# A change to a kernel

A Trainium2 kernel in raw Bass. Each change is traced through the code before it is run; then its result is given, and at the end why.

## The inputs

The reference program's inputs, by name, type and shape:

~~~text
L0_attn_hidden_states: float32 [2, 1024, 128]
L0_attn_ln_w: float32 [128]
L0_attn_ln_b: float32 [128]
L0_attn_in_proj_w: float32 [128, 512]
L0_attn_in_proj_b: float32 [512]
L0_attn_conv_w: float32 [256, 4]
L0_attn_conv_b: float32 [256]
L0_attn_x_proj_w: float32 [256, 96]
L0_attn_dt_proj_w: float32 [64, 256]
L0_attn_dt_proj_b: float32 [256]
L0_attn_A_log: float32 [256, 16]
L0_attn_D: float32 [256]
L0_attn_out_proj_w: float32 [256, 128]
L0_attn_out_proj_b: float32 [128]
L0_ffn_w1_w: float32 [512, 128]
L0_ffn_w1_s: float32 [512]
L0_ffn_w2_w: float32 [512, 128]
L0_ffn_w2_s: float32 [512]
L0_ffn_h1_w: float32 [512, 512]
L0_ffn_h1_s: float32 [512]
L0_ffn_h2_w: float32 [512, 512]
L0_ffn_h2_s: float32 [512]
L0_ffn_w3_w: float32 [128, 512]
L0_ffn_w3_s: float32 [128]
L1_attn_w_qkv: float32 [3072, 128]
L1_attn_w_out: float32 [128, 1024]
L1_attn_b_out: float32 [128]
L1_ffn_input_ids: int32 [2, 64]
L1_ffn_gate_w: float32 [16, 128]
L1_ffn_gate_b: float32 [16]
L1_ffn_w13: float32 [16, 128, 128]
L1_ffn_w2: float32 [16, 128, 64]
L1_ffn_w13_s: float32 [128, 128]
L1_ffn_w2_s: float32 [128, 64]
~~~

## The kernel

This version passes the check below. Parts that the changes do not touch are left out, as marked.

~~~python
from contextlib import ExitStack
import concourse.bass as bass
from concourse import mybir
F32 = mybir.dt.float32
F32R = mybir.dt.float32r
BF16 = mybir.dt.bfloat16
U32 = mybir.dt.uint32
ALU = mybir.AluOpType
ACT = mybir.ActivationFunctionType
AX = mybir.AxisListType
P = 128
BATCH = 2
SEQ = 1024
TOK = BATCH * SEQ
CH = 512
NCH = TOK // CH
EPS = 1e-5
BIG = 1e30
HID = 512
KH = HID // P
E_IN = 256
EB = E_IN // P
STATES = 16
RANK = 64
TAPS = 4
EXPERTS = 16
INTER = 64
TOPK = 4
PAIRS = EXPERTS // 2
ROUTE_SCALE = 2.5
HEADS = 16
HD = 64
SCALE = HD ** -0.5
Z_THRESH = 1.5
BLK = SEQ // P
class Lane:
    def __init__(self, name, engine, done):
        self.name, self.engine, self.done = name, engine, done
        self.count, self.seen = 0, {}
    def after(self, *marks):
        for source, value in marks:
            if self.seen.get(source.name, 0) < value:
                self.engine.wait_ge(source.done, value)
                self.seen[source.name] = value
        return self.engine
    def mark(self, instruction, step=1):
        instruction.then_inc(self.done, step)
        self.count += step
        return (self, self.count)
class Loads:
    def __init__(self, name, done):
        self.name, self.done, self.count = name, done, 0
    def start(self, engine, dst, src):
        engine.dma_start(dst, src).then_inc(self.done, 16)
        self.count += 16
    def all(self):
        return (self, self.count)
class Ring:
    def __init__(self, tiles):
        self.tiles, self.free, self.turn = tiles, [[] for _ in tiles], -1
    def next(self):
        self.turn += 1
        i = self.turn % len(self.tiles)
        return self.tiles[i], self.free[i], i
class Core:
    pass
def barrier(c):
    lanes = (c.pe, c.act, c.dve, c.pool)
    for lane in (*lanes, c.sp):
        lane.after(*[(other, other.count) for other in lanes if other.count])
def layernorm(c, src, src_ready, dst, scratch, banks, w=None, b=None):
    pe, act, dve = c.pe, c.act, c.dve
    cols = [slice(ch * CH, (ch + 1) * CH) for ch in range(NCH)]
    mean_ps, var_ps = banks[:NCH], banks[NCH:2 * NCH]
    centred, ready = [], []
    for ch in range(NCH):
        mean_done = pe.mark(pe.after(src_ready[ch]).matmul(
            mean_ps[ch], c.mean_mat[:], src[:, cols[ch]], start=True, stop=True))
        centred.append(dve.mark(dve.after(mean_done, src_ready[ch]).tensor_tensor(
            dst[:, cols[ch]], src[:, cols[ch]], mean_ps[ch], ALU.subtract)))
    squared = [act.mark(act.after(centred[ch]).activation(
        scratch[:, cols[ch]], dst[:, cols[ch]], ACT.Square)) for ch in range(NCH)]
    for ch in range(NCH):
        var_done = pe.mark(pe.after(squared[ch]).matmul(
            var_ps[ch], c.mean_mat[:], scratch[:, cols[ch]], start=True, stop=True))
        std_done = act.mark(act.after(var_done).activation(
            scratch[:, cols[ch]], var_ps[ch], ACT.Sqrt, bias=c.eps[:, 0:1]))
        inv_done = dve.mark(dve.after(std_done).reciprocal(scratch[:, cols[ch]], scratch[:, cols[ch]]))
        done = dve.mark(dve.after(inv_done).tensor_tensor(
            dst[:, cols[ch]], dst[:, cols[ch]], scratch[:, cols[ch]], ALU.mult))
        if w is not None:
            done = dve.mark(dve.after(done).tensor_scalar(
                dst[:, cols[ch]], dst[:, cols[ch]], w, b, ALU.mult, ALU.add))
        ready.append(done)
    return ready
def ffn(nc, c, t):
    pe, act, dve = c.pe, c.act, c.dve
    with ExitStack() as mem:
        def sb(name, shape, dt=F32):
            return mem.enter_context(nc.sbuf_tensor(f"{name}_{t}", shape, dt))
        xn = sb("ffn_xn", [P, TOK])
        scratch = sb("ffn_scratch", [P, TOK])
        silu = Ring([sb(f"ffn_silu{i}", [P, CH]) for i in range(4)])
        hid = [[sb(f"ffn_hid{layer}{j}", [P, KH, CH]) for j in range(2)] for layer in range(3)]
        hid_free = [[[], []] for _ in range(3)]
        banks = [mem.enter_context(nc.psum_tensor(f"ffn_ps{i}_{t}", [P, CH], F32))[:] for i in range(8)]
        xn_ready = layernorm(c, c.x, c.x_ready, xn, scratch, banks)
        ring = Ring(banks)
        for i in range(8):
            ring.free[i] = [xn_ready[-1]]
        pe.after(c.ffn_loads.all())
        act.after(c.ffn_loads.all())
        dve.after(c.ffn_loads.all(), c.half_s3_ready)
        for first in range(0, NCH, 2):
            ready = [[None] * KH for _ in range(2)]
            for m in range(KH):
                for j in range(2):
# ... lines 118 to 121 left out
                    gate_done = pe.mark(pe.after(xn_ready[ch], *gate_free).matmul(
                        gate_ps, c.w1[:, m * P:(m + 1) * P], rhs, start=True, stop=True))
                    up_done = pe.mark(pe.after(*up_free).matmul(
                        up_ps, c.w2[:, m * P:(m + 1) * P], rhs, start=True, stop=True))
                    silu_sb, silu_free, si = silu.next()
                    silu_done = act.mark(act.after(gate_done, *silu_free).activation(
                        silu_sb[:], gate_ps, ACT.Silu, scale=c.s1[:, m:m + 1]))
                    ring.free[gi] = [silu_done]
                    ready[j][m] = dve.mark(dve.after(up_done, silu_done, *hid_free[0][j]).scalar_tensor_tensor(
                        hid[0][j][:, m, :], up_ps, c.s2[:, m:m + 1], silu_sb[:], ALU.mult, ALU.mult))
                    ring.free[ui] = silu.free[si] = [ready[j][m]]
            for layer, (w, s) in enumerate(((c.h1, c.sh1), (c.h2, c.sh2))):
                following = [[None] * KH for _ in range(2)]
                for m in range(KH):
                    for j in range(2):
# ... lines 137 to 143 left out
                        following[j][m] = act.mark(act.after(layer_done, *hid_free[layer + 1][j]).activation(
                            hid[layer + 1][j][:, m, :], ps, ACT.Gelu, scale=s[:, m:m + 1]))
                        ring.free[i] = [following[j][m]]
                        if m == KH - 1:
                            hid_free[layer][j] = [layer_done]
                ready = following
            for j in range(2):
# ... lines 151 to 159 left out
                c.x_ready[ch] = dve.mark(dve.after(out_done).scalar_tensor_tensor(
                    c.x[:, cols], ps, c.half_s3[:, 0:1], c.x[:, cols], ALU.mult, ALU.add))
                ring.free[i] = [c.x_ready[ch]]
        barrier(c)
def mamba(nc, c):
    pe, act, dve, pool = c.pe, c.act, c.dve, c.pool
    with ExitStack() as mem:
        def sb(name, shape, dt=F32):
            return mem.enter_context(nc.sbuf_tensor(name, shape, dt))
        res = sb("mb_res", [P, TOK])
        hs = sb("mb_hs", [P, TOK])
        neg_a = sb("mb_neg_a", [P, EB, STATES])
        conv_in = sb("mb_conv_in", [P, EB, TAPS - 1 + SEQ])
        gate = sb("mb_gate", [P, EB, SEQ])
        xs = sb("mb_xs", [P, EB, SEQ])
        dt = sb("mb_dt", [P, EB, SEQ])
        dtx = sb("mb_dtx", [P, EB, SEQ])
        low_rank = sb("mb_low_rank", [RANK, SEQ])
        bc = sb("mb_bc", [RANK, SEQ], F32R)
        e_neg = sb("mb_e_neg", [P, SEQ])
        log1p = sb("mb_log1p", [P, SEQ])
        d_a = Ring([sb(f"mb_d_a{i}", [P, SEQ]) for i in range(3)])
        d_bx = Ring([sb(f"mb_d_bx{i}", [P, SEQ]) for i in range(3)])
        state = Ring([sb(f"mb_state{i}", [P, SEQ]) for i in range(3)])
        hc = Ring([sb(f"mb_hc{i}", [P, SEQ]) for i in range(3)])
        c_sb = Ring([sb(f"mb_c{i}", [P, SEQ]) for i in range(2)])
        scratch = d_a.tiles
        pieces = [mem.enter_context(nc.psum_tensor(f"mb_ps{i}", [P, 2 * CH], F32)) for i in range(4)]
        halves = [p[:, h * CH:(h + 1) * CH] for p in pieces for h in range(2)]
        norm_scratch = sb("mb_norm_scratch", [P, TOK])
        res_ready = layernorm(c, c.x, c.x_ready, res, norm_scratch, halves)
        barrier(c)
        hs_ready = layernorm(c, res, res_ready, hs, norm_scratch, halves, c.ln_w[:, 0:1], c.ln_b[:, 0:1])
        barrier(c)
        exp_a = act.mark(act.after(c.mamba_loads.all()).activation(neg_a[:], c.a_log[:], ACT.Exp))
        a_ready = dve.mark(dve.after(exp_a).tensor_scalar(neg_a[:], neg_a[:], -1.0, None, ALU.mult))
        pad_ready = dve.mark(dve.engine.memset(conv_in[:, :, 0:TAPS - 1], 0.0))
        pe.after(c.mamba_loads.all())
        dve.after(c.mamba_loads.all())
        for b in range(BATCH):
            ring = Ring(pieces)
            for i in range(4):
                ring.free[i] = [(dve, dve.count)]
            tok = [slice(b * SEQ + h * CH, b * SEQ + (h + 1) * CH) for h in range(2)]
            half = [slice(h * CH, (h + 1) * CH) for h in range(2)]
            proj_ready = []
            for m in range(2 * EB):
                ps, free, i = ring.next()
                pe.after(*free)
                for h in range(2):
                    mm = pe.after(hs_ready[2 * b + h]).matmul(
                        ps[:, half[h]], c.in_w[:, m * P:(m + 1) * P], hs[:, tok[h]], start=True, stop=True)
                proj_done = pe.mark(mm)
                if m < EB:
                    dst, func = conv_in[:, m, TAPS - 1:], ACT.Identity
                else:
                    dst, func = gate[:, m - EB, :], ACT.Sigmoid
                proj_ready.append(act.mark(act.after(proj_done, (dve, dve.count)).activation(
                    dst, ps[:], func, bias=c.in_b[:, m:m + 1])))
                ring.free[i] = [proj_ready[-1]]
            xs_ready = []
            for eb in range(EB):
                done = dve.mark(dve.after(proj_ready[eb], pad_ready).tensor_scalar(
                    xs[:, eb, :], conv_in[:, eb, 0:SEQ], c.conv_w[:, eb, 0:1], c.conv_b[:, eb:eb + 1],
                    ALU.mult, ALU.add))
                for k in range(1, TAPS):
                    done = dve.mark(dve.after(done).scalar_tensor_tensor(
                        xs[:, eb, :], conv_in[:, eb, k:k + SEQ], c.conv_w[:, eb, k:k + 1], xs[:, eb, :],
                        ALU.mult, ALU.add))
                xs_ready.append(act.mark(act.after(done).activation(xs[:, eb, :], xs[:, eb, :], ACT.Silu)))
            ps, free, i = ring.next()
# ... lines 231 to 278 left out
            def add_to_y(hc_i, hc_tile, eb, n, hc_ready):
                pe.after(hc_ready)
                if n == 0:
                    pe.after((dve, b_free[0][1]))
                for h in range(2):
                    mm = pe.engine.matmul(y_ps[eb][:, half[h]], c.ident[:], hc_tile[:, half[h]],
                                          start=(n == 0), stop=(n == STATES - 1))
                hc.free[hc_i] = [pe.mark(mm)]
                return hc.free[hc_i][0]
            for n in range(STATES):
# ... lines 289 to 313 left out
                for eb in range(EB):
# ... lines 315 to 317 left out
                    scan_done = dve.mark(dve.after(decay_done, input_done, *free).tensor_tensor_scan(
                        s_tile[:], a_tile[:], x_tile[:], 0.0, ALU.mult, ALU.add))
                    d_a.free[ai] = d_bx.free[xi] = [scan_done]
                    h_tile, free, hi = hc.next()
                    hc_done = pool.mark(pool.after(scan_done, c_ready, *free).tensor_tensor(
                        h_tile[:], s_tile[:], c_tile[:], ALU.mult))
                    state.free[si] = [hc_done]
                    c_sb.free[ci] = [hc_done]
                    pending.append((hi, h_tile, eb, n, hc_done))
                    if len(pending) > 2:
                        add_to_y(*pending.pop(0))
# ... lines 329 to 331 left out
            for eb in range(EB):
                skip = dve.mark(dve.after(y_done).scalar_tensor_tensor(
                    dtx[:, eb, :], xs[:, eb, :], c.d_skip[:, eb:eb + 1], y_ps[eb][:], ALU.mult, ALU.add))
                y_ready.append(dve.mark(dve.after(skip, proj_ready[EB + eb]).tensor_tensor(
                    dtx[:, eb, :], dtx[:, eb, :], gate[:, eb, :], ALU.mult)))
            pe.after(*b_free)
            for h in range(2):
# ... lines 339 to 342 left out
            for h in range(2):
                with_res = dve.mark(dve.after(out_done).scalar_tensor_tensor(
                    res[:, tok[h]], b_ps[:, half[h]], c.out_b[:, 0:1], res[:, tok[h]], ALU.add, ALU.add))
                c.x_ready[2 * b + h] = dve.mark(dve.after(with_res).tensor_tensor(
                    c.x[:, tok[h]], c.x[:, tok[h]], res[:, tok[h]], ALU.add))
        barrier(c)
def moe(nc, c, t):
    pe, act, dve = c.pe, c.act, c.dve
    tiles = TOK // P
    with ExitStack() as mem:
        def sb(name, shape, dt=F32):
            return mem.enter_context(nc.sbuf_tensor(f"{name}_{t}", shape, dt))
        xn = sb("moe_xn", [P, TOK])
        scratch = sb("moe_scratch", [P, TOK])
        scores = sb("moe_scores", [P, tiles, EXPERTS])
        biased = sb("moe_biased", [P, tiles, EXPERTS])
        top = sb("moe_top", [P, tiles, 8])
        top_at = sb("moe_top_at", [P, tiles, 8], U32)
        top_f = sb("moe_top_f", [P, tiles, TOPK])
        hits = sb("moe_hits", [P, tiles, EXPERTS, TOPK])
        comb = sb("moe_comb", [P, tiles, EXPERTS])
        total = sb("moe_total", [P, tiles])
        comb_t = sb("moe_comb_t", [EXPERTS, TOK])
        silu = Ring([sb(f"moe_silu{i}", [P, CH]) for i in range(3)])
        prod = Ring([sb(f"moe_prod{i}", [P, CH]) for i in range(3)])
        hid = [sb(f"moe_hid{j}", [P, PAIRS + 1, CH]) for j in range(2)]
        hid_free = [[], []]
        banks = [mem.enter_context(nc.psum_tensor(f"moe_ps{i}_{t}", [P, CH], F32))[:] for i in range(8)]
        xn_ready = layernorm(c, c.x, c.x_ready, xn, scratch, banks)
        pe.after(c.moe_loads.all())
        dve.after(c.moe_loads.all())
        gate_ps = banks[0][:, 0:tiles * EXPERTS]
        pe.after(*xn_ready)
        for i in range(tiles):
            mm = pe.engine.matmul(gate_ps[:, i * EXPERTS:(i + 1) * EXPERTS], xn[:, i * P:(i + 1) * P],
                                  c.gate_w[:], start=True, stop=True)
        logits_done = pe.mark(mm)
        flat = scores[:].rearrange("p t e -> p (t e)")
        scores_done = act.mark(act.after(logits_done).activation(flat, gate_ps, ACT.Sigmoid))
        biased_done = dve.mark(dve.after(scores_done).tensor_tensor(
            biased[:].rearrange("p t e -> p (t e)"), flat, c.gate_b[:], ALU.add))
        dve.after(biased_done)
        for i in range(tiles):
            found = dve.mark(dve.engine.max(top[:, i, :], biased[:, i, :]))
        dve.after(found)
        for i in range(tiles):
            found = dve.mark(dve.engine.max_index(top_at[:, i, :], top[:, i, :], biased[:, i, :]))
        as_float = dve.mark(dve.after(found).tensor_copy(top_f[:], top_at[:, :, 0:TOPK]))
        compared = dve.mark(dve.after(as_float).tensor_tensor(
            hits[:], c.expert_no[:].rearrange("p (a e k) -> p a e k", a=1, k=1).to_broadcast([P, tiles, EXPERTS, TOPK]),
            top_f[:].rearrange("p t (a k) -> p t a k", a=1).to_broadcast([P, tiles, EXPERTS, TOPK]),
            ALU.is_equal))
        chosen = dve.mark(dve.after(compared).tensor_reduce(comb[:], hits[:], AX.X, ALU.add))
# ... lines 396 to 414 left out
        def experts_in(ch):
            rhs = xn[:, ch * CH:(ch + 1) * CH]
            ready = []
            for p in range(PAIRS + 1):
                shared = p == PAIRS
                M = INTER if shared else P
# ... lines 421 to 446 left out
        def experts_out(ch, ready):
            cols = slice(ch * CH, (ch + 1) * CH)
            ps, free, i = ring.next()
            pe.after(*free)
            for p in range(PAIRS):
                pe.after(ready[p]).matmul(ps, c.experts_w2[:, p, :], hid[ch % 2][:, p, :], start=(p == 0), stop=False)
            out_done = pe.mark(pe.after(ready[PAIRS]).matmul(
                ps, c.shared_w2[:], hid[ch % 2][0:INTER, PAIRS, :], start=False, stop=True))
            hid_free[ch % 2] = [out_done]
            c.x_ready[ch] = dve.mark(dve.after(out_done).tensor_tensor(c.x[:, cols], c.x[:, cols], ps, ALU.add))
            ring.free[i] = [c.x_ready[ch]]
        ready = None
        for ch in range(NCH):
            following = experts_in(ch)
            if ready is not None:
                experts_out(ch - 1, ready)
            ready = following
        experts_out(NCH - 1, ready)
        barrier(c)
def attention(nc, c):
    pe, act, dve, pool = c.pe, c.act, c.dve, c.pool
    NH = BATCH * HEADS
    with ExitStack() as mem:
        def sb(name, shape, dt=F32, where=mem):
            return where.enter_context(nc.sbuf_tensor(name, shape, dt))
        w_qk = sb("at_w_qk", [P, 2, HEADS, HD])
        wv_hi = sb("at_wv_hi", [P, HEADS * HD], F32R)
        wv_lo = sb("at_wv_lo", [P, HEADS * HD], F32R)
        head_w = [(sb(f"at_head_w_hi{i}", [P, 2, 2, HD], F32R), sb(f"at_head_w_lo{i}", [P, 2, 2, HD], F32R))
                  for i in range(2)]
        head_w_free = [[], []]
        xn_hi = sb("at_xn_hi", [P, TOK], F32R)
        xn_lo = sb("at_xn_lo", [P, TOK], F32R)
        with ExitStack() as early:
            wv_raw = sb("at_wv_raw", [P, HEADS * HD], where=early)
            xn = sb("at_xn", [P, TOK], where=early)
            scratch = sb("at_scratch", [P, TOK], where=early)
            banks = [early.enter_context(nc.psum_tensor(f"at_nps{i}", [P, CH], F32))[:] for i in range(8)]
            c.sp.after(c.ffn_loads.all(), c.mamba_loads.all())
            c.attn_loads.start(nc.sync, w_qk[:].rearrange("p a h d -> p (a h d)"), c.w_qkv_dram[:, 0:2 * HEADS * HD])
            c.attn_loads.start(nc.sync, wv_raw[:], c.w_qkv_dram[:, 2 * HEADS * HD:])
            xn_ready = layernorm(c, c.x, c.x_ready, xn, scratch, banks)
            w_rounded = act.mark(act.after(c.attn_loads.all()).activation(wv_hi[:], wv_raw[:], ACT.Copy))
            pool.mark(pool.after(w_rounded).tensor_tensor(wv_lo[:], wv_raw[:], wv_hi[:].bitcast(F32), ALU.subtract))
            for ch in range(NCH):
                cols = slice(ch * CH, (ch + 1) * CH)
                rounded = act.mark(act.after(xn_ready[ch]).activation(xn_hi[:, cols], xn[:, cols], ACT.Copy))
                dve.mark(dve.after(rounded).tensor_tensor(
                    xn_lo[:, cols], xn[:, cols], xn_hi[:, cols].bitcast(F32), ALU.subtract))
            barrier(c)
        SLOTS = 3
        K1 = [sb(f"at_k1_{i}", [P, SEQ], F32R) for i in range(SLOTS)]
        K2 = [sb(f"at_k2_{i}", [HD + BLK, SEQ], F32R) for i in range(SLOTS)]
        Q1 = [sb(f"at_q1_{i}", [P, SEQ], F32R) for i in range(SLOTS)]
        Q2 = [sb(f"at_q2_{i}", [HD + BLK, SEQ], F32R) for i in range(SLOTS)]
        slot_free = [[] for _ in range(SLOTS)]
        E = Ring([sb(f"at_e{i}", [P, SEQ]) for i in range(2)])
        V = sb("at_v", [P, BLK, HEADS // 2, 3, HD])
        mask_row = sb("at_mask_row", [P, SEQ])
        keep_diag = sb("at_keep_diag", [P, BLK, P], BF16)
        junk_exp = Ring([sb(f"at_junk_exp{i}", [P, SEQ], BF16) for i in range(2)])
        junk_diag = Ring([sb(f"at_junk_diag{i}", [P, P], BF16) for i in range(2)])
        junk_max = Ring([sb(f"at_junk_max{i}", [P, SEQ], BF16) for i in range(2)])
        pv_sb = sb("at_pv_sb", [P, SEQ])
        den = sb("at_den", [P, SEQ])
        heads_out = sb("at_heads_out", [P, SEQ])
        small = {k: [sb(f"at_{k}{i}", [P, BLK]) for i in range(SLOTS)] for k in
                 ("neg_diag", "sums", "diag", "dev", "dev2", "keep", "mask_col", "row_max", "shift")}
        ones_col = {k: [sb(f"at_{k}{i}", [P, 1]) for i in range(SLOTS)] for k in
                    ("row_sum", "neg_mean", "sq_sum", "limit", "varies")}
        a_ps, st_ps, pv_ps, misc_ps = [mem.enter_context(nc.psum_tensor(f"at_ps{i}", [P, 2 * CH], F32))
                                       for i in range(4)]
        half = [slice(h * CH, (h + 1) * CH) for h in range(2)]
        a_free, st_free, pv_free, misc_free = [], [], [], []
        v_ready = [None] * BLK
        v_free = [[] for _ in range(BLK)]
        marks = [dict() for _ in range(NH)]
        mask_row_free, keep_diag_free, pv_sb_free, out_free = [], [], [], []
        for i in range(SLOTS):
            ones_ready = dve.mark(dve.engine.memset(K2[i][HD:HD + BLK, :].bitcast(F32), 1.0))
        v_ones = pool.mark(pool.engine.memset(V[:, :, :, 1, :].rearrange("p b h d -> p (b h) d"), 1.0))
        def head_weights(h):
            hi, lo = head_w[h % 2]
            free = head_w_free[h % 2]
            for qk in range(2):
                raw = w_qk[:, qk, h % HEADS, :].rearrange("p (a d) -> p a d", a=1).to_broadcast([P, 2, HD])
                rounded = pool.mark(pool.after(*free).tensor_copy(hi[:, qk, :, :], raw))
                marks[h]["w"] = pool.mark(pool.after(rounded).tensor_tensor(
                    lo[:, qk, :, :], raw, hi[:, qk, :, :].bitcast(F32), ALU.subtract))
        def project(h, queries):
            nonlocal misc_free
            s, b = h % SLOTS, h // HEADS
            hi, lo = (w[:, 0 if queries else 1, :, :].rearrange("p a d -> p (a d)") for w in head_w[h % 2])
            both, split = (Q1, Q2) if queries else (K1, K2)
            pe.after(marks[h]["w"], *misc_free)
            for hf in range(2):
                tok = slice(b * SEQ + hf * CH, b * SEQ + (hf + 1) * CH)
                for n, (w, x) in enumerate(((hi, xn_hi), (lo, xn_hi), (hi, xn_lo))):
                    mm = pe.engine.matmul(misc_ps[:, half[hf]], w, x[:, tok], start=(n == 0), stop=(n == 2))
            done = pe.mark(mm)
            head_w_free[h % 2] = [done]
            rounded = act.mark(act.after(done, *slot_free[s]).activation(both[s][:], misc_ps[:], ACT.Copy))
            if queries:
                rest = dve.mark(dve.after(rounded, *slot_free[s]).tensor_tensor(
                    split[s][0:HD, :], misc_ps[0:HD, :], both[s][0:HD, :].bitcast(F32), ALU.subtract))
                marks[h]["q"] = [rounded, rest]
            else:
                copied = dve.mark(dve.after(rounded, *slot_free[s]).tensor_copy(
                    split[s][0:HD, :], both[s][0:HD, :].bitcast(F32)))
                rest = dve.mark(dve.after(rounded).tensor_tensor(
                    both[s][HD:P, :], misc_ps[HD:P, :], both[s][HD:P, :].bitcast(F32), ALU.subtract))
                marks[h]["k"] = [copied, rest, ones_ready]
            misc_free = [rest]
        def values(b, blk):
            nonlocal misc_free
            pe.after(*misc_free)
            tok = slice(b * SEQ + blk * P, b * SEQ + (blk + 1) * P)
            for hf in range(2):
                wcol = slice(hf * CH, (hf + 1) * CH)
                for n, (x, w) in enumerate(((xn_hi, wv_hi), (xn_lo, wv_hi), (xn_hi, wv_lo))):
                    mm = pe.engine.matmul(misc_ps[:, half[hf]], x[:, tok], w[:, wcol], start=(n == 0), stop=(n == 2))
            done = pe.mark(mm)
            act.after(done, *v_free[blk])
            for odd in range(2):
                src = misc_ps[:].rearrange("p (h two d) -> p h two d", two=2, d=HD)[:, :, odd, :]
                copied = act.mark(act.engine.activation(V[:, blk, :, 2 * odd, :], src, ACT.Copy))
            v_ready[blk] = copied
            misc_free = [copied]
        def scores_a(h, blk):
# ... lines 576 to 579 left out
            for hf in range(2):
                pe.engine.matmul(a_ps[:, half[hf]], Q1[s][:, q], K1[s][:, half[hf]], start=True, stop=False)
            for hf in range(2):
                mm = pe.engine.matmul(a_ps[:, half[hf]], Q2[s][0:HD, q], K2[s][0:HD, half[hf]], start=False, stop=True)
            done = pe.mark(mm)
            junk, free, i = junk_diag.next()
            diag_done = dve.mark(dve.after(done, *free).tensor_tensor_reduce(
                out=junk[:], in0=a_ps[:, q], in1=c.ident[:], scale=-SCALE, scalar=0.0,
                op0=ALU.mult, op1=ALU.add, accum_out=small["neg_diag"][s][:, blk:blk + 1]))
            junk_diag.free[i] = [diag_done]
            junk, free, i = junk_exp.next()
            sum_done = act.mark(act.after(diag_done, *free).activation(
                junk[:], a_ps[:], ACT.Exp, scale=SCALE, bias=small["neg_diag"][s][:, blk:blk + 1],
                accum_out=small["sums"][s][:, blk:blk + 1]))
            junk_exp.free[i] = a_free = [sum_done]
            marks[h]["sums"] = sum_done
        def statistics(h):
            nonlocal misc_free
            s = h % SLOTS
            t = {k: v[s] for k, v in small.items()} | {k: v[s] for k, v in ones_col.items()}
            done = dve.mark(dve.after(marks[h]["sums"]).reciprocal(t["diag"][:], t["sums"][:]))
            done = dve.mark(dve.after(done).tensor_reduce(t["row_sum"][:], t["diag"][:], AX.X, ALU.add))
            summed = pe.mark(pe.after(done, *misc_free).matmul(
                misc_ps[:, 0:1], c.ones[:], t["row_sum"][:], start=True, stop=True))
            done = dve.mark(dve.after(summed).tensor_scalar(t["neg_mean"][:], misc_ps[:, 0:1], -1.0 / SEQ, None, ALU.mult))
            done = dve.mark(dve.after(done).tensor_scalar(t["dev"][:], t["diag"][:], t["neg_mean"][:, 0:1], None, ALU.add))
            done = dve.mark(dve.after(done).tensor_tensor_reduce(
                out=t["dev2"][:], in0=t["dev"][:], in1=t["dev"][:], scale=1.0, scalar=0.0,
                op0=ALU.mult, op1=ALU.add, accum_out=t["sq_sum"][:, 0:1]))
            summed = pe.mark(pe.after(done).matmul(misc_ps[:, 0:1], c.ones[:], t["sq_sum"][:], start=True, stop=True))
            dve.mark(dve.after(summed).tensor_scalar(
                t["limit"][:], misc_ps[:, 0:1], Z_THRESH ** 2 / (SEQ - 1), None, ALU.mult))
            done = dve.mark(dve.engine.tensor_scalar(t["varies"][:], misc_ps[:, 0:1], 0.0, None, ALU.is_gt))
            misc_free = [done]
            done = dve.mark(dve.after(done).tensor_scalar(
                t["keep"][:], t["dev2"][:], t["limit"][:, 0:1], t["varies"][:, 0:1], ALU.is_le, ALU.mult))
            marks[h]["keep"] = done
            marks[h]["mask_col"] = dve.mark(dve.after(done).tensor_scalar(
                t["mask_col"][:], t["keep"][:], BIG, -BIG, ALU.mult, ALU.add))
            spread = pool.mark(pool.after(done, *keep_diag_free).tensor_tensor(
                keep_diag[:], c.ident[:].rearrange("p (a q) -> p a q", a=1).to_broadcast([P, BLK, P]),
                t["keep"][:].rearrange("p (k a) -> p k a", a=1).to_broadcast([P, BLK, P]), ALU.mult))
            marks[h]["keep_diag"] = spread
        def mask_rows(h):
            nonlocal misc_free, keep_diag_free
            pe.after(marks[h]["keep_diag"], *misc_free)
            for hf in range(2):
                mm = pe.engine.matmul(misc_ps[:, half[hf]], c.ones_bf[:],
                                      keep_diag[:].rearrange("p k q -> p (k q)")[:, half[hf]], start=True, stop=True)
            done = pe.mark(mm)
            keep_diag_free = [done]
            marks[h]["mask_row"] = act.mark(act.after(done, *mask_row_free).activation(
                mask_row[:], misc_ps[:], ACT.Identity, scale=BIG, bias=c.neg_big[:, 0:1]))
            misc_free = [marks[h]["mask_row"]]
        def row_max(h, blk):
            nonlocal misc_free, mask_row_free
            s = h % SLOTS
            pe.after(*misc_free)
            for hf in range(2):
                mm = pe.engine.matmul(misc_ps[:, half[hf]], Q1[s][:, blk * P:(blk + 1) * P], K1[s][:, half[hf]],
                                      start=True, stop=True)
            done = pe.mark(mm)
            junk, free, i = junk_max.next()
            marks[h]["max"] = dve.mark(dve.after(done, marks[h]["mask_row"], *free).tensor_tensor_reduce(
                out=junk[:], in0=misc_ps[:], in1=mask_row[:], scale=1.0, scalar=-3e38,
                op0=ALU.add, op1=ALU.max, accum_out=small["row_max"][s][:, blk:blk + 1]))
            junk_max.free[i] = misc_free = mask_row_free = [marks[h]["max"]]
        def shift_rows(h):
            nonlocal misc_free
            s = h % SLOTS
            done = dve.mark(dve.after(marks[h]["max"], marks[h]["mask_col"]).scalar_tensor_tensor(
                small["shift"][s][:], small["mask_col"][s][:], -1.0, small["row_max"][s][:], ALU.mult, ALU.add))
            turned = pe.mark(pe.after(done, *misc_free).transpose(misc_ps[0:BLK, 0:P], small["shift"][s][:], c.ident[:]))
            marks[h]["shift"] = dve.mark(dve.after(turned).tensor_tensor(
                Q2[s][HD:HD + BLK, :].rearrange("k (b q) -> k b q", b=BLK),
                misc_ps[0:BLK, 0:P].rearrange("k (a q) -> k a q", a=1).to_broadcast([BLK, BLK, P]),
                c.neg_blocks[0:BLK, :].rearrange("k (b q) -> k b q", b=BLK), ALU.mult))
            misc_free = [marks[h]["shift"]]
        def scores_st(h, blk):
            nonlocal st_free
            s = h % SLOTS
            keys = slice(blk * P, (blk + 1) * P)
            pe.after(marks[h]["shift"], *st_free)
            for hf in range(2):
                pe.engine.matmul(st_ps[:, half[hf]], K1[s][:, keys], Q1[s][:, half[hf]], start=True, stop=False)
            for hf in range(2):
                mm = pe.engine.matmul(st_ps[:, half[hf]], K2[s][:, keys], Q2[s][:, half[hf]], start=False, stop=True)
            done = pe.mark(mm)
            tile, free, i = E.next()
            exp_done = act.mark(act.after(done, marks[h]["mask_col"], *free).activation(
                tile[:], st_ps[:], ACT.Exp, scale=SCALE, bias=small["mask_col"][s][:, blk:blk + 1]))
            st_free = [exp_done]
            marks[h][("e", blk)] = (tile, i, exp_done)
            if blk == BLK - 1:
                slot_free[s] = [done, exp_done]
        def weigh(h, blk):
            nonlocal pv_free, pv_sb_free
            tile, i, exp_done = marks[h][("e", blk)]
            pair, odd = (h % HEADS) // 2, h % 2
            pe.after(exp_done, v_ready[blk], v_ones)
            if blk == 0:
                pe.after(*pv_free)
            lhs = V[:, blk, pair, odd:odd + 2, :]
            for hf in range(2):
                mm = pe.engine.matmul(pv_ps[:, half[hf]], lhs, tile[:, half[hf]], start=(blk == 0), stop=(blk == BLK - 1))
            done = pe.mark(mm)
            E.free[i] = [done]
            v_free[blk] = [done]
            if blk == BLK - 1:
                copied = act.mark(act.after(done, *pv_sb_free).activation(pv_sb[:], pv_ps[:], ACT.Copy))
                pv_free = [copied]
                marks[h]["pv"] = copied
        def normalise(h):
            nonlocal pv_sb_free
            odd = h % 2
            vals, dens = (slice(HD, P), slice(0, HD)) if odd else (slice(0, HD), slice(HD, P))
            done = dve.mark(dve.after(marks[h]["pv"]).tensor_scalar(den[dens, :], pv_sb[dens, :], 1.0 / BIG, None, ALU.max))
            done = dve.mark(dve.after(done).reciprocal(den[vals, :], den[dens, :]))
            done = dve.mark(dve.after(done, *out_free).tensor_tensor(
                heads_out[vals, :], pv_sb[vals, :], den[vals, :], ALU.mult))
            pv_sb_free = [done]
            marks[h]["out"] = done
        def project_out(h):
            nonlocal misc_free, out_free
            pair, b = (h % HEADS) // 2, h // HEADS
            pe.after(marks[h]["out"], marks[h - 1]["out"], *misc_free)
            for hf in range(2):
                mm = pe.engine.matmul(misc_ps[:, half[hf]], c.w_out[:, pair, :], heads_out[:, half[hf]], start=True, stop=True)
            done = pe.mark(mm)
            out_free = [done]
            cols = slice(b * SEQ, (b + 1) * SEQ)
            if pair == 0:
                added = dve.mark(dve.after(done).scalar_tensor_tensor(
                    c.x[:, cols], misc_ps[:], c.b_out[:, 0:1], c.x[:, cols], ALU.add, ALU.add))
            else:
                added = dve.mark(dve.after(done, c.x_ready[2 * b]).tensor_tensor(
                    c.x[:, cols], c.x[:, cols], misc_ps[:], ALU.add))
            misc_free = [added]
            c.x_ready[2 * b] = c.x_ready[2 * b + 1] = added
        def at(t, offset, n):
            h, k = divmod(t - offset, BLK)
            return (h, k) if 0 <= h < NH and 0 <= k < n else None
        pe.after(c.attn_out_loads.all())
        dve.after(c.attn_out_loads.all())
        for blk in range(BLK):
            values(0, blk)
        for t in range(-4, BLK * NH + 3 * BLK + 4):
            if w := at(t, 0, BLK):
                scores_a(*w)
            if w := at(t, BLK, 1):
                statistics(w[0])
            if w := at(t, BLK + 1, 1):
                mask_rows(w[0])
            if w := at(t, BLK + 2, 4):
                row_max(w[0], 2 * w[1])
            if w := at(t, 2 * BLK - 2, 1):
                shift_rows(w[0])
# ... lines 737 to 742 left out
            if w := at(t, -2, 1):
                project(w[0], True)
            if w := at(t, -1, 1):
                project(w[0], False)
# ... lines 747 to 756 left out
def build(nc, a, out, stages):
    c = Core()
    with ExitStack() as mem:
        def sb(name, shape, dt=F32):
            return mem.enter_context(nc.sbuf_tensor(name, shape, dt))
        def sem(name):
            return mem.enter_context(nc.semaphore(name))
# ... lines 764 to 777 left out
        c.mean_mat = sb("mean_mat", [P, P])
# ... lines 779 to 781 left out
        c.eps = sb("eps", [P, 1])
        c.neg_big = sb("neg_big", [P, 1])
        for ch in range(NCH):
# ... lines 785 to 787 left out
        def load(group, queue, name, shape):
            tile = sb(name, shape)
            group.start(queue, tile[:], a[name])
            return tile
# ... lines 792 to 813 left out
        with ExitStack() as before_attention:
            persistent, mem_sb = sb, before_attention
            def load_early(group, queue, name, shape):
                tile = before_attention.enter_context(nc.sbuf_tensor(name, shape, F32))
                group.start(queue, tile[:], a[name])
                return tile
# ... lines 820 to 846 left out
            c.pick = before_attention.enter_context(nc.sbuf_tensor("pick_r", [RANK, 2 * STATES], F32R))
# ... lines 848 to 861 left out
        for ch in range(NCH):
# ... lines 863 to 866 left out
        for group in (stores, c.ffn_loads, c.mamba_loads, c.moe_loads, c.attn_loads, c.attn_out_loads):
            nc.sync.wait_ge(group.done, group.count)
def laid_out(v):
    import numpy as np
    def blocks(w, k):
        return np.ascontiguousarray(w.reshape(k, P, -1).transpose(1, 0, 2))
    def cols(w, k):
        return np.ascontiguousarray(w.reshape(k, P).T)
    T = lambda w: np.ascontiguousarray(w.T)
# ... lines 876 to 880 left out
    pick = np.tile(np.eye(2 * STATES, dtype=np.float32), (2, 1))
# ... lines 882 to 886 left out
    return {
# ... lines 888 to 908 left out
        "gate_b": np.ascontiguousarray(np.broadcast_to(np.tile(v[M + "gate_b"], TOK // P), (P, TOK // P * EXPERTS))),
# ... lines 910 to 914 left out
STAGES = "fmgeah"
def kernel(**inputs):
    import numpy as np
    import concourse.bacc as bacc
    from concourse.bass_utils import run_bass_kernel_spmd
    nc = bacc.Bacc("TRN2", target_bir_lowering=False, num_devices=1)
    arrays = {k: np.ascontiguousarray(w) for k, w in laid_out({k: np.asarray(w) for k, w in inputs.items()}).items()}
    aps = {k: nc.dram_tensor(f"in_{k}", w.shape, mybir.dt.from_np(w.dtype), kind="ExternalInput").ap()
           for k, w in arrays.items()}
    out = nc.dram_tensor("out", (P, TOK), F32, kind="ExternalOutput").ap()
    build(nc, aps, out, STAGES)
    result = run_bass_kernel_spmd(nc, [{f"in_{k}": w for k, w in arrays.items()}], core_ids=[0])
    return np.ascontiguousarray(result.results[0]["out"].T).reshape(BATCH, SEQ, P)
~~~

## The check

Each version is built for the chip and then run in the instruction-level simulator with its race detector on. The run must end, and the outputs must be finite and agree with the reference within bounds. A version can fail by a data race, a semaphore race, a deadlock, NaN or inf, wrong values, a read of memory that it has not written, or a refusal by the build. The simulator fills memory that was never written with NaN and refuses most reads of bytes that still belong to an earlier tile. The race detector takes semaphore waits and drains, with what follows from them, as order. Queue order serves between TensorE's matmuls and transposes, except in the row-tile case below; on another engine it does not order a compute instruction's write after an earlier compute instruction's read, whatever the distance. It also counts as data races, when nothing orders them, two engines on one PSUM bank and 32-partition quadrant, reads included; two matmuls from different row tiles of one tiling mode into one bank and quadrant; and two Pool instructions in which different Q7 cores both read or both write the same 16 partitions, the cores being counted from each operand's start partition. A wait on an engine's compute instruction covers its earlier compute instructions. Most reads of SBUF or PSUM bytes last written under another tensor's name are refused, padding included.

## Change 1, to the kernel above

~~~diff
--- before.py
+++ after.py
@@ -72,6 +72,7 @@
     pe, act, dve = c.pe, c.act, c.dve
     cols = [slice(ch * CH, (ch + 1) * CH) for ch in range(NCH)]
     mean_ps, var_ps = banks[:NCH], banks[NCH:2 * NCH]
+    act.engine.preload_act_table_set("natural_log_exp_and_others")
     centred, ready = [], []
     for ch in range(NCH):
         mean_done = pe.mark(pe.after(src_ready[ch]).matmul(
@@ -79,15 +80,19 @@
         centred.append(dve.mark(dve.after(mean_done, src_ready[ch]).tensor_tensor(
             dst[:, cols[ch]], src[:, cols[ch]], mean_ps[ch], ALU.subtract)))
     squared = [act.mark(act.after(centred[ch]).activation(
-        scratch[:, cols[ch]], dst[:, cols[ch]], ACT.Square)) for ch in range(NCH)]
+        scratch[:, 0, cols[ch]], dst[:, cols[ch]], ACT.Square)) for ch in range(NCH)]
     for ch in range(NCH):
+        inv, sq = scratch[:, 0, cols[ch]], scratch[:, 1, cols[ch]]
         var_done = pe.mark(pe.after(squared[ch]).matmul(
-            var_ps[ch], c.mean_mat[:], scratch[:, cols[ch]], start=True, stop=True))
-        std_done = act.mark(act.after(var_done).activation(
-            scratch[:, cols[ch]], var_ps[ch], ACT.Sqrt, bias=c.eps[:, 0:1]))
-        inv_done = dve.mark(dve.after(std_done).reciprocal(scratch[:, cols[ch]], scratch[:, cols[ch]]))
-        done = dve.mark(dve.after(inv_done).tensor_tensor(
-            dst[:, cols[ch]], dst[:, cols[ch]], scratch[:, cols[ch]], ALU.mult))
+            var_ps[ch], c.mean_mat[:], scratch[:, 0, cols[ch]], start=True, stop=True))
+        log_done = act.mark(act.after(var_done).activation(inv, var_ps[ch], ACT.Ln, bias=c.eps[:, 0:1]))
+        inv_done = act.mark(act.after(log_done).activation(inv, inv, ACT.Exp, scale=-0.5))
+        inv2_done = act.mark(act.after(inv_done).activation(sq, inv, ACT.Square))
+        ratio = dve.mark(dve.after(inv2_done).scalar_tensor_tensor(
+            sq, var_ps[ch], c.eps[:, 0:1], sq, ALU.add, ALU.mult))
+        better = dve.mark(dve.after(ratio).scalar_tensor_tensor(sq, sq, 3.0, inv, ALU.subtract, ALU.mult))
+        done = dve.mark(dve.after(better).scalar_tensor_tensor(
+            dst[:, cols[ch]], dst[:, cols[ch]], -0.5, sq, ALU.mult, ALU.mult))
         if w is not None:
             done = dve.mark(dve.after(done).tensor_scalar(
                 dst[:, cols[ch]], dst[:, cols[ch]], w, b, ALU.mult, ALU.add))
@@ -99,7 +104,7 @@
         def sb(name, shape, dt=F32):
             return mem.enter_context(nc.sbuf_tensor(f"{name}_{t}", shape, dt))
         xn = sb("ffn_xn", [P, TOK])
-        scratch = sb("ffn_scratch", [P, TOK])
+        scratch = sb("ffn_scratch", [P, 2, TOK])
         silu = Ring([sb(f"ffn_silu{i}", [P, CH]) for i in range(4)])
         hid = [[sb(f"ffn_hid{layer}{j}", [P, KH, CH]) for j in range(2)] for layer in range(3)]
         hid_free = [[[], []] for _ in range(3)]
@@ -170,9 +175,9 @@
         hs = sb("mb_hs", [P, TOK])
         neg_a = sb("mb_neg_a", [P, EB, STATES])
         conv_in = sb("mb_conv_in", [P, EB, TAPS - 1 + SEQ])
-        gate = sb("mb_gate", [P, EB, SEQ])
+        gate_dt = sb("mb_gate_dt", [P, 2, EB, SEQ])
+        gate, dt = gate_dt[:, 0], gate_dt[:, 1]
         xs = sb("mb_xs", [P, EB, SEQ])
-        dt = sb("mb_dt", [P, EB, SEQ])
         dtx = sb("mb_dtx", [P, EB, SEQ])
         low_rank = sb("mb_low_rank", [RANK, SEQ])
         bc = sb("mb_bc", [RANK, SEQ], F32R)
@@ -183,10 +188,9 @@
         state = Ring([sb(f"mb_state{i}", [P, SEQ]) for i in range(3)])
         hc = Ring([sb(f"mb_hc{i}", [P, SEQ]) for i in range(3)])
         c_sb = Ring([sb(f"mb_c{i}", [P, SEQ]) for i in range(2)])
-        scratch = d_a.tiles
         pieces = [mem.enter_context(nc.psum_tensor(f"mb_ps{i}", [P, 2 * CH], F32)) for i in range(4)]
         halves = [p[:, h * CH:(h + 1) * CH] for p in pieces for h in range(2)]
-        norm_scratch = sb("mb_norm_scratch", [P, TOK])
+        norm_scratch = gate_dt[:].rearrange("p a e t -> p a (e t)")
         res_ready = layernorm(c, c.x, c.x_ready, res, norm_scratch, halves)
         barrier(c)
         hs_ready = layernorm(c, res, res_ready, hs, norm_scratch, halves, c.ln_w[:, 0:1], c.ln_b[:, 0:1])
@@ -353,7 +357,7 @@
         def sb(name, shape, dt=F32):
             return mem.enter_context(nc.sbuf_tensor(f"{name}_{t}", shape, dt))
         xn = sb("moe_xn", [P, TOK])
-        scratch = sb("moe_scratch", [P, TOK])
+        scratch = sb("moe_scratch", [P, 2, TOK])
         scores = sb("moe_scores", [P, tiles, EXPERTS])
         biased = sb("moe_biased", [P, tiles, EXPERTS])
         top = sb("moe_top", [P, tiles, 8])
@@ -480,7 +484,7 @@
         with ExitStack() as early:
             wv_raw = sb("at_wv_raw", [P, HEADS * HD], where=early)
             xn = sb("at_xn", [P, TOK], where=early)
-            scratch = sb("at_scratch", [P, TOK], where=early)
+            scratch = sb("at_scratch", [P, 2, TOK], where=early)
             banks = [early.enter_context(nc.psum_tensor(f"at_nps{i}", [P, CH], F32))[:] for i in range(8)]
             c.sp.after(c.ffn_loads.all(), c.mamba_loads.all())
             c.attn_loads.start(nc.sync, w_qk[:].rearrange("p a h d -> p (a h d)"), c.w_qkv_dram[:, 0:2 * HEADS * HD])
@@ -509,6 +513,7 @@
         junk_max = Ring([sb(f"at_junk_max{i}", [P, SEQ], BF16) for i in range(2)])
         pv_sb = sb("at_pv_sb", [P, SEQ])
         den = sb("at_den", [P, SEQ])
+        inv = sb("at_inv", [P, SEQ])
         heads_out = sb("at_heads_out", [P, SEQ])
         small = {k: [sb(f"at_{k}{i}", [P, BLK]) for i in range(SLOTS)] for k in
                  ("neg_diag", "sums", "diag", "dev", "dev2", "keep", "mask_col", "row_max", "shift")}
@@ -521,7 +526,7 @@
         v_ready = [None] * BLK
         v_free = [[] for _ in range(BLK)]
         marks = [dict() for _ in range(NH)]
-        mask_row_free, keep_diag_free, pv_sb_free, out_free = [], [], [], []
+        mask_row_free, keep_diag_free, pv_sb_free, out_free, inv_free = [], [], [], [], []
         for i in range(SLOTS):
             ones_ready = dve.mark(dve.engine.memset(K2[i][HD:HD + BLK, :].bitcast(F32), 1.0))
         v_ones = pool.mark(pool.engine.memset(V[:, :, :, 1, :].rearrange("p b h d -> p (b h) d"), 1.0))
@@ -530,7 +535,7 @@
             free = head_w_free[h % 2]
             for qk in range(2):
                 raw = w_qk[:, qk, h % HEADS, :].rearrange("p (a d) -> p a d", a=1).to_broadcast([P, 2, HD])
-                rounded = pool.mark(pool.after(*free).tensor_copy(hi[:, qk, :, :], raw))
+                rounded = pool.mark(pool.after((pool, pool.count), *free).tensor_copy(hi[:, qk, :, :], raw))
                 marks[h]["w"] = pool.mark(pool.after(rounded).tensor_tensor(
                     lo[:, qk, :, :], raw, hi[:, qk, :, :].bitcast(F32), ALU.subtract))
         def project(h, queries):
@@ -616,7 +621,7 @@
             marks[h]["keep"] = done
             marks[h]["mask_col"] = dve.mark(dve.after(done).tensor_scalar(
                 t["mask_col"][:], t["keep"][:], BIG, -BIG, ALU.mult, ALU.add))
-            spread = pool.mark(pool.after(done, *keep_diag_free).tensor_tensor(
+            spread = pool.mark(pool.after(done, (pool, pool.count), *keep_diag_free).tensor_tensor(
                 keep_diag[:], c.ident[:].rearrange("p (a q) -> p a q", a=1).to_broadcast([P, BLK, P]),
                 t["keep"][:].rearrange("p (k a) -> p k a", a=1).to_broadcast([P, BLK, P]), ALU.mult))
             marks[h]["keep_diag"] = spread
@@ -690,13 +695,18 @@
                 pv_free = [copied]
                 marks[h]["pv"] = copied
         def normalise(h):
-            nonlocal pv_sb_free
+            nonlocal pv_sb_free, inv_free
             odd = h % 2
             vals, dens = (slice(HD, P), slice(0, HD)) if odd else (slice(0, HD), slice(HD, P))
             done = dve.mark(dve.after(marks[h]["pv"]).tensor_scalar(den[dens, :], pv_sb[dens, :], 1.0 / BIG, None, ALU.max))
-            done = dve.mark(dve.after(done).reciprocal(den[vals, :], den[dens, :]))
-            done = dve.mark(dve.after(done, *out_free).tensor_tensor(
-                heads_out[vals, :], pv_sb[vals, :], den[vals, :], ALU.mult))
+            done = act.mark(act.after(done, *inv_free).activation(inv[dens, :], den[dens, :], ACT.Ln))
+            done = act.mark(act.after(done).activation(inv[dens, :], inv[dens, :], ACT.Exp, scale=-1.0))
+            ratio = pool.mark(pool.after(done, (pool, pool.count)).tensor_tensor(den[dens, :], den[dens, :], inv[dens, :], ALU.mult))
+            done = dve.mark(dve.after(ratio).scalar_tensor_tensor(
+                inv[vals, :], den[dens, :], 2.0, inv[dens, :], ALU.subtract, ALU.mult))
+            done = dve.mark(dve.after(done, *out_free).scalar_tensor_tensor(
+                heads_out[vals, :], pv_sb[vals, :], -1.0, inv[vals, :], ALU.mult, ALU.mult))
+            inv_free = [done]
             pv_sb_free = [done]
             marks[h]["out"] = done
         def project_out(h):
@@ -721,6 +731,7 @@
             return (h, k) if 0 <= h < NH and 0 <= k < n else None
         pe.after(c.attn_out_loads.all())
         dve.after(c.attn_out_loads.all())
+        act.engine.preload_act_table_set("natural_log_exp_and_others")
         for blk in range(BLK):
             values(0, blk)
         for t in range(-4, BLK * NH + 3 * BLK + 4):
~~~

### Trace

Step 1. Hunks in order.
- layernorm, first hunk: an unmarked `preload_act_table_set` on ACT.
- layernorm, second hunk: squares go to `scratch[:, 0, ...]`. Sqrt plus reciprocal become Ln, Exp and Square on ACT, then three DVE `scalar_tensor_tensor`. `var_ps` gains a DVE reader.
- ffn, moe and attention: `scratch` becomes [P, 2, TOK].
- mamba: `gate` and `dt` become halves of `gate_dt`, which also serves as `norm_scratch`. `scratch = d_a.tiles` and the old `norm_scratch` go.
- attention: new `at_inv` and `inv_free`; `(pool, pool.count)` waits in `head_weights` and `statistics`; `normalise` rewritten over ACT, Pool and DVE; a second preload.

Step 2. Layernorm arithmetic. With v = var + eps, Ln then Exp with `scale=-0.5` gives y ≈ v^-0.5, and Square gives y². `ratio` computes (var + eps)·y², `better` computes (r − 3)·y, and the last line computes dst·(−0.5)·(r − 3)·y = dst·y·(3 − r)/2. That is one Newton step with the right sign. The input to Ln is a mean of squares plus 1e-5, so it is positive. The Trainium skill gives a 400 ULP budget for exp; the Newton step squares that relative error, so accuracy is not a concern.

Step 3. Layernorm ordering, ch = 0. Squares land in `scratch[:, 0, 0:512]`, and the PE reads them. Could Ln overwrite them while the matmul still reads? `act.after(var_done)` closes that. Exp rewrites `inv` in place after `log_done`; Square reads it after `inv_done`. DVE starts `ratio` after `inv2_done`, and a wait on an ACT mark covers the earlier Ln, so ACT's read of `var_ps[0]` is over before DVE reads that bank. For ch = 1, ACT reads bank 5 while DVE may still read bank 4; each slice of 512 fp32 is a full 2 KiB bank. ch = 3 uses bank 7. `better` waits on `ratio` and the final product on `better`. No pair is left unordered.

Step 4. Legality there. `ratio` has one PSUM tensor input, `var_ps[ch]`, and one SBUF tensor, `sq`; the skill's PSUM page allows one PSUM tensor input to a VectorE instruction. All operands start at partition 0. In-place `sq` has identical input and output patterns.

Step 5. Who uses the banks next? In ffn every ring slot waits on `xn_ready[-1]`, a DVE mark later than all `ratio` reads, so a matmul into banks 4–7 is ordered. In moe, `pe.after(*xn_ready)` precedes the gate matmuls. Mamba and attention put `barrier(c)` after their layernorms.

Step 6. Mamba alias. `gate_dt` is [P, 2, 2, 1024]; the rearrange gives [P, 2, 2048], matching both index forms. Does the second layernorm overwrite scratch still in use? The first barrier closes it. Does the Sigmoid into `gate[:, m - EB, :]` hit a pending scratch read? The second barrier precedes all of it. Gate and dt are read under the same tensor name as written, and gate is fully written for m = 2 and 3 before its reads. `gate` is now an access pattern, and `gate[:, eb, :]` indexes three dims properly. The removed name `scratch` appears in no printed mamba line; lines 231 to 278 are left out and are not guessed at.

Step 7. `normalise` arithmetic. `den` is at least 1e-30, so Ln ≥ about −69 and Exp stays near 1e30, finite. r = den·y, then (r − 2)·y, then pv·(−1)·that = pv·y·(2 − r). The sign is right.

Step 8. `normalise` ordering, h = 0: dens = 64:128, vals = 0:64. DVE writes `den[64:]`; ACT waits on it and writes `inv[64:]` twice, the second after the first. Pool waits on ACT and multiplies `den[64:]` in place. DVE waits on `ratio` and writes `inv[0:64]`, then waits on itself for `heads_out`. h = 1: ACT writes `inv[0:64]`, which DVE read at h = 0; `*inv_free` is the final DVE mark and closes it. DVE then writes `inv[64:]`, read at h = 0 by Pool and DVE: DVE had waited on `ratio`, and its own read was waited on by the final product. h = 2 rewrites `den[64:]`: the same two waits cover the earlier Pool access and DVE read. h = 31 repeats the h = 1 pattern.

Step 9. Operand starts. `den[dens]` and `inv[dens]` share a start quadrant, as do `pv_sb[vals]` and `inv[vals]`. Only an output moves to the other half, so the two-input hang condition is not met. Pool reads no PSUM.

Step 10. Pool cores. The operand at partition 64 is counted from its start, so core 0 takes partitions 64–79 there, while full-height instructions give those to core 4. The skill's GPSIMD page says consecutive Pool instructions do not synchronise the cores. Does some neighbour lack a wait? The ratio has `(pool, pool.count)`. Successors can be the first `tensor_copy` of `head_weights`, which now waits on the count, with its subtraction behind it, which waits on `rounded`, the `spread`, which waits on the count, or, at the end, another ratio, which waits on the count too. At qk = 1 the copy waits again. `wv_lo` and `v_ones` come before any ratio. Every printed Pool instruction next to a ratio is separated.

Step 11. Deadlock. ACT now waits on DVE inside `normalise`, but every mark named was issued earlier in program order, so the waits form no cycle. Each lane's semaphore is raised only by its own engine's compute instructions, and each group of loads is waited for at its total, so no semaphore wait is ambiguous.

Step 12. Space. Mamba loses 8 KiB. Early attention gains 8 KiB but ends at 65,536 bytes before the late tiles. Late attention: 171,420 bytes before, plus 4,096 for `at_inv`, gives 175,516. The limit is about 212,992, leaving 37,476 for persistent tiles. `x`, `w_out`, the square matrices, the moe weights implied by their use and `neg_blocks` take roughly 36 KiB, so the margin could be thin or gone. Their allocations sit in left-out parts of `build`, so the total cannot be formed; this stays a real risk of refusal.

Step 13. Preload. The named set holds exp and ln by the skill's ScalarE page; what the builder does with the call is not stated. Functions outside that set still need their own loads, which the skill says a compiler pass inserts.

Step 14. Weighing. No race, cycle or bad value follows from the printed lines. The riskiest new access is Pool's `ratio` at partition 64 among full-height Pool work, closed by the `(pool, pool.count)` waits on both sides. The remaining doubt is SBUF space for `at_inv`. The forecast is that it passes, with a build refusal as the main alternative.

Verdict before the run: it passes the check (chance of passing: 69 in 100).

### Result

The version passed the check.

## Why change 1 passed

A near version was refused by the build:

~~~text
AssertionError: ran out of SBUF while allocating tensor mb_norm_scratch (dt.float32[128, 2, 2048]); need 16384B, have 16320B (base=213024, top=229344)
  line 935, in kernel: build(nc, aps, out, STAGES)
  line 862, in build: mamba(nc, c)
  line 193, in mamba: norm_scratch = sb("mb_norm_scratch", [P, 2, TOK])
  line 172, in sb: return mem.enter_context(nc.sbuf_tensor(name, shape, dt))
~~~

From that version to this one (the hunks that bear on the fault; 5 others are left out):

~~~diff
--- before.py
+++ after.py
@@ -175,7 +176,7 @@
         neg_a = sb("mb_neg_a", [P, EB, STATES])
         conv_in = sb("mb_conv_in", [P, EB, TAPS - 1 + SEQ])
-        gate = sb("mb_gate", [P, EB, SEQ])
+        gate_dt = sb("mb_gate_dt", [P, 2, EB, SEQ])
+        gate, dt = gate_dt[:, 0], gate_dt[:, 1]
         xs = sb("mb_xs", [P, EB, SEQ])
-        dt = sb("mb_dt", [P, EB, SEQ])
         dtx = sb("mb_dtx", [P, EB, SEQ])
         low_rank = sb("mb_low_rank", [RANK, SEQ])
@@ -188,8 +189,7 @@
         hc = Ring([sb(f"mb_hc{i}", [P, SEQ]) for i in range(3)])
         c_sb = Ring([sb(f"mb_c{i}", [P, SEQ]) for i in range(2)])
-        scratch = d_a.tiles
         pieces = [mem.enter_context(nc.psum_tensor(f"mb_ps{i}", [P, 2 * CH], F32)) for i in range(4)]
         halves = [p[:, h * CH:(h + 1) * CH] for p in pieces for h in range(2)]
-        norm_scratch = sb("mb_norm_scratch", [P, 2, TOK])
+        norm_scratch = gate_dt[:].rearrange("p a e t -> p a (e t)")
         res_ready = layernorm(c, c.x, c.x_ready, res, norm_scratch, halves)
         barrier(c)
~~~

The decider is the builder's space check, seen in the message. The two-plane norm scratch needs 2 × 2048 × 4 = 16,384 B per partition. The near version allocated it as its own `mb_norm_scratch` beside separate `gate` and `dt`; at base 213,024 under top 229,344 only 16,320 B remained, 64 B short.

This version makes `gate_dt` as [P, 2, EB, SEQ], also 16,384 B, exactly the old `gate` plus `dt`, and sets `norm_scratch = gate_dt[:].rearrange("p a e t -> p a (e t)")`. The large request disappears. Against the passing kernel, these mamba tiles fall from 24,576 B to 16,384 B; there the scratch was a single 8,192 B plane.

Sharing is safe because the lifetimes are disjoint. `barrier(c)` stands between the two layernorms, which both use the scratch, and again after the second, before the Sigmoid writes `gate`. The printed reads of `gate` follow that write, under the same tensor name. The uses of `dt` lie in left-out lines; the clean run covers them.

The refusal came at allocation, so how the near version would have run is not run.

On a chip. No chip run of this version is shown, and a pass in the simulator leaves that open.

The trace in hindsight. The forecast was right. Step 6 decided it: it found the alias's shape and both barriers. Step 12 saw that mamba loses 8 KiB but placed the space risk on `at_inv`; the message shows that in the near version a separate scratch in mamba missed by 64 B. Recounted, 65,536, 171,420 and 175,516 hold. The message gives a top of 229,344, not 212,992, but does not show where addresses start, so the 37,476 margin is unconfirmed. The "roughly 36 KiB" is a guess about left-out `build` lines. Step 11 rests partly on the left-out calls of `normalise`. The pass settles the space doubt, and shows that the removed `scratch` was not needed.

To carry over. When a scratch tile doubles in a phase already near the SBUF top, add up that phase's tiles in bytes, with the persistent ones; where the scratch shares a later tensor's storage, check that its last use is ordered before that tensor's first write, as the barriers do here.
